# A change to a kernel

A Trainium2 kernel in raw Bass. Each change is traced through the code before it is run; then its result is given, and at the end why.

## The inputs

From the reference program:

~~~python
kernel_name = 'mk_hybrid_d4_jaxref_r8_c36e2b'
~~~

The reference program's inputs, by name, type and shape:

~~~text
L0_attn_a_hidden_states: float32 [2, 1024, 128]
L0_attn_a_Wq: float32 [128, 128]
L0_attn_a_Wk: float32 [128, 128]
L0_attn_a_Wv: float32 [128, 128]
L0_attn_a_Wb: float32 [4, 128]
L0_attn_a_conv_q_w: float32 [128, 4]
L0_attn_a_conv_k_w: float32 [128, 4]
L0_attn_a_conv_v_w: float32 [128, 4]
L0_attn_a_fir_short_filt: float32 [4, 32, 5]
L0_attn_a_fir_long_filt: float32 [4, 32, 64]
L0_attn_a_gate_W1: float32 [128, 144]
L0_attn_a_gate_b1: float32 [128]
L0_attn_a_gate_W2: float32 [4, 128]
L0_attn_a_gate_b2: float32 [4]
L0_attn_a_gate_copy_bias: float32 [4]
L0_attn_a_gate_log_temp: float32 [4]
L0_attn_a_o_norm_w: float32 [32]
L0_attn_a_Wo: float32 [128, 128]
L0_attn_b_W_in: float32 [512, 128]
L0_attn_b_conv_w: float32 [256, 4]
L0_attn_b_conv_b: float32 [256]
L0_attn_b_W_x: float32 [40, 256]
L0_attn_b_W_dt: float32 [256, 8]
L0_attn_b_b_dt: float32 [256]
L0_attn_b_A_log: float32 [256, 16]
L0_attn_b_D: float32 [256]
L0_attn_b_W_out: float32 [128, 256]
L0_ffn_ln_g: float32 [128]
L0_ffn_ln_b: float32 [128]
L0_ffn_abel_w: float32 [128, 128]
L0_ffn_abel_b: float32 [128]
L0_ffn_gate_w_moe: float32 [128, 8]
L0_ffn_gate_b_moe: float32 [8]
L0_ffn_w1: float32 [8, 128, 512]
L0_ffn_b1: float32 [8, 512]
L0_ffn_w2: float32 [8, 512, 128]
L0_ffn_b2: float32 [8, 128]
L0_ffn_gens: float32 [3, 128, 128]
L0_ffn_mix_w: float32 [256, 1]
L0_ffn_mix_b: float32 [1]
L1_attn_a_Wq: float32 [128, 128]
L1_attn_a_Wk: float32 [128, 128]
L1_attn_a_Wv: float32 [128, 128]
L1_attn_a_Wo: float32 [128, 128]
L1_attn_b_w_qk: float32 [128, 128]
L1_attn_b_w_v: float32 [128, 128]
L1_attn_b_w_out: float32 [128, 128]
L1_attn_b_b_out: float32 [128]
L1_attn_b_rotations: float32 [16, 8, 4]
L1_ffn_w1_w: float32 [512, 128]
L1_ffn_w1_s: float32 [512]
L1_ffn_w2_w: float32 [512, 128]
L1_ffn_w2_s: float32 [512]
L1_ffn_h1_w: float32 [512, 512]
L1_ffn_h1_s: float32 [512]
L1_ffn_h2_w: float32 [512, 512]
L1_ffn_h2_s: float32 [512]
L1_ffn_w3_w: float32 [128, 512]
L1_ffn_w3_s: float32 [128]
L2_attn_a_mu0: float32 [128]
L2_attn_a_W_x0: float32 [160, 128]
L2_attn_a_W_x2: float32 [128, 160]
L2_attn_a_x_bias: float32 [5, 128]
L2_attn_a_W_r: float32 [64, 128]
L2_attn_a_W_w1: float32 [64, 128]
L2_attn_a_W_w2: float32 [64, 64]
L2_attn_a_b_w2: float32 [64]
L2_attn_a_W_k: float32 [64, 128]
L2_attn_a_W_v: float32 [128, 128]
L2_attn_a_W_g: float32 [128, 128]
L2_attn_a_bonus: float32 [4, 16]
L2_attn_a_gn_weight: float32 [128]
L2_attn_a_gn_bias: float32 [128]
L2_attn_a_W_o: float32 [128, 128]
L2_attn_b_WQ: float32 [128, 128]
L2_attn_b_WK: float32 [128, 128]
L2_attn_b_WV: float32 [128, 128]
L2_ffn_router_w: float32 [128, 16]
L2_ffn_wg_r: float32 [16, 128, 32]
L2_ffn_wu_r: float32 [16, 128, 32]
L2_ffn_wd_r: float32 [16, 32, 128]
L2_ffn_wg_s: float32 [2, 128, 64]
L2_ffn_wu_s: float32 [2, 128, 64]
L2_ffn_wd_s: float32 [2, 64, 128]
L3_attn_a_queries_weight: float32 [128, 128]
L3_attn_b_Wq: float32 [128, 128]
L3_attn_b_bq: float32 [128]
L3_attn_b_Wk: float32 [128, 128]
L3_attn_b_bk: float32 [128]
L3_attn_b_Wv: float32 [128, 128]
L3_attn_b_bv: float32 [128]
L3_attn_b_Wo: float32 [128, 128]
L3_attn_b_bo: float32 [128]
L3_ffn_Wg: float32 [128, 8]
L3_ffn_W1: float32 [8, 128, 512]
L3_ffn_b1: float32 [8, 512]
L3_ffn_W2: float32 [8, 512, 128]
L3_ffn_b2: float32 [8, 128]
~~~

## The kernel

This version passes the check below. Parts that the changes do not touch are left out, as marked.

~~~python
from contextlib import ExitStack, contextmanager
import numpy as np
import concourse.bass as bass
from concourse import mybir
F32 = mybir.dt.float32
BF16 = mybir.dt.bfloat16
U32 = mybir.dt.uint32
ALU = mybir.AluOpType
ACT = mybir.ActivationFunctionType
AX = mybir.AxisListType
P = 128
D = 128
BATCH = 2
SEQ = 1024
NTOK = BATCH * SEQ
# ... lines 16 to 49 left out
def blk(i, n=BLK):
    return slice(i * n, (i + 1) * n)
# ... lines 52 to 62 left out
def layernorm(k, src, dst, gain=None, shift=None, beside=None):
    nc, PS = k.nc, k.PS
# ... lines 65 to 111 left out
def layernorm_twice(k, src, once, twice, gain, shift, beside=None):
    nc, PS = k.nc, k.PS
# ... lines 114 to 187 left out
def l3_ffn(k):
    nc, PS, W = k.nc, k.PS, k.W
    E, C, ST = 8, 4, CAP // P
    TILES, PAIRS = E * ST, 2 * NTILE
# ... lines 192 to 405 left out
                def take(e):
                    dve.wait_ge(y_ready, e + 1)
                    nc.vector.tensor_tensor(Y[:, e, :, :], PS[:, 4 + e % 2, 0:CAP].rearrange("p (a b) -> p a b", b=D),
                                            W["L3_ffn_b2"][:, e, :].unsqueeze(1).to_broadcast([P, ST, D]), ALU.add).then_inc(y_taken, 1)
# ... lines 410 to 437 left out
def expm_product(k):
    nc, PS, g = k.nc, k.PS, k.W["L0_ffn_gens"]
# ... lines 440 to 443 left out
    with ExitStack() as st:
# ... lines 445 to 447 left out
        SUM = [sb("ex_s0"), sb("ex_s1"), sb("ex_s2")]
# ... lines 449 to 534 left out
def l0_ffn(k):
    nc, PS, W = k.nc, k.PS, k.W
    E, C = 8, 4
    PAIRS, TB = 2 * NTILE, BLK // P
    TILES = 2 * NTOK // P + E - 1
# ... lines 540 to 545 left out
    with ExitStack() as st:
# ... lines 547 to 555 left out
        FIRST, COUNT, FULL = sb("mr_first", [P, E]), sb("mr_count", [P, E]), sb("mr_full", [P, E, NTILE])
        HELD, ENDS, BASE, ONES = sb("mr_held", [P, E]), sb("mr_ends", [P, E]), sb("mr_base", [P, 2, E]), sb("mr_ones", [P, E])
        PAST, OWNER = sb("mr_past", [P, TILES, E]), sb("mr_owner", [P, TILES])
        STEPS = sb("mr_steps", [P, 3, TILES], U32)
# ... lines 560 to 569 left out
        halves = lambda a: a.rearrange("p (a b) -> p a b", b=BLK)
# ... lines 571 to 833 left out
                def take(n):
                    step = nc.values_load(STEPS[0:1, 2, n:n + 1], engines=[mybir.EngineType.DVE], min_val=0, max_val=(E - 1) * D, skip_runtime_bounds_check_because=within)
                    dve.wait_ge(y_ready, n + 1)
                    nc.vector.tensor_tensor(Y[:, n, :], PS[:, 4 + n % 2, 0:P], b2[:, bass.ds(step, D)], ALU.add).then_inc(y_taken, 1)
# ... lines 838 to 885 left out
def l1_ffn(k):
    nc, PS, W = k.nc, k.PS, k.W
    C = 4
    layernorm(k, k.X, k.XN)
    with ExitStack() as st:
        S, HA, HB, G = (k.sbuf(st, "l1f_" + n, [P, C, BLK], F32) for n in ("S", "HA", "HB", "G"))
        UP_BANK = (5, 6, 7, 4)
        with stage(nc, "s_ready", "s_done", "up_ready", "a_done", "h1_ready", "h1_done", "h2_ready", "h2_done", "y_ready", "added") as (block, s_ready, s_done, up_ready, a_done, h1_ready, h1_done, h2_ready, h2_done, y_ready, added):
# ... lines 894 to 907 left out
                def first(b):
                    for c in range(C):
                        pe.wait_ge(s_done, C * b + c + 1)
                        for q in range(C):
                            pe.wait_ge(a_done, C * b + q + 1)
                            mm = nc.tensor.matmul(PS[:, c, :], W["L1_ffn_h1"][:, q, blk(c, P)], HA[:, q, :], start=(q == 0), stop=(q == C - 1))
                        mm.then_inc(h1_ready, 1)
# ... lines 915 to 934 left out
            def _(act):
# ... lines 936 to 941 left out
                def first(b):
                    for c in range(C):
                        act.wait_ge(h1_ready, C * b + c + 1)
                        if b and c == 0:
                            act.wait_ge(h2_ready, C * b)
                        nc.scalar.activation(HB[:, c, :], PS[:, c, :], ACT.Gelu, scale=W["L1_ffn_h1_s"][:, c:c + 1]).then_inc(h1_done, 1)
# ... lines 948 to 975 left out
def l2_ffn(k):
    nc, PS, W = k.nc, k.PS, k.W
    E, C, CUTS = 16, 4, 3
    STEPS, UPS, EARLY = NBLK * C, NBLK * (C + 1), 2 * (C + 1)
    ROWS = CUTS * E
    with ExitStack() as st:
# ... lines 982 to 990 left out
        G = sb("l2f_G", [P, 3, BLK])
# ... lines 992 to 1147 left out
HG = 4
NT = SEQ // P
# ... lines 1150 to 1154 left out
def head_attention(k, pre, causal):
    nc, PS, W = k.nc, k.PS, k.W
    HALF = NT // 2
    if causal:
        first = [(i, 0, min(i + 1, HALF) * P) for i in range(NT)] + [(i, BLK, (i + 1) * P) for i in range(HALF, NT)]
        first.sort()
        spans = [(j, j, NT) for j in range(NT)]
    else:
        first = [(i, max(i - 1, 0) * P, min(i + 2, NT) * P) for i in range(NT)]
# ... lines 1164 to 1176 left out
    SLOTS = 3
# ... lines 1178 to 1181 left out
    RAW = PLACE + SLOPES
    FULL = RAW + 3
# ... lines 1184 to 1190 left out
    with ExitStack() as st:
# ... lines 1192 to 1224 left out
        with ExitStack() as early:
# ... lines 1226 to 1271 left out
            with stage(nc, "proj", "v_proj", "high_done", "rest_done", "mid_done", "low_done", "v_out", "made") as (
# ... lines 1273 to 1318 left out
                def _(dve):
# ... lines 1320 to 1330 left out
                    def take_values(b):
                        dve.wait_ge(v_proj, b + 1)
                        src = PS[:, 6 + b % 2, :].rearrange("p (t h d) -> p t h d", t=HALF, h=16)
# ... lines 1334 to 1366 left out
        PT = sb("at_pt", [P, SLOTS, HG, BLK])
        OT, ON, OC = sb("at_ot", [P, 2, BLK]), sb("at_on", [P, BATCH, NT, P]), sb("at_oc", [P, 2, BLK])
        with stage(nc, "s_ready", "s_maxed", "padded", "m_turned", "own_d", "m_split", "st_ready", "exp_done", "pv_done",
# ... lines 1370 to 1374 left out
            def _(pe):
# ... lines 1376 to 1386 left out
                def score(u, x, t):
# ... lines 1388 to 1397 left out
                    rows = lane_rows(lane, RAW)
# ... lines 1399 to 1401 left out
                def mask(bank, at, kind, lane):
                    rows = lane_rows(lane, 64)
# ... lines 1404 to 1414 left out
                def score_turned(u, x, t):
# ... lines 1416 to 1422 left out
                    rows = lane_rows(lane, FULL)
# ... lines 1424 to 1623 left out
def l2b(k):
    nc, PS, W = k.nc, k.PS, k.W
# ... lines 1626 to 1632 left out
    UNITS, SLOTS = len(units), 3
    with ExitStack() as st:
# ... lines 1635 to 1637 left out
        V = sb("l2b_v", [P, BATCH * NT, P])
        ABOVE = sb("l2b_above", [P, P], BF16)
        Z = sb("l2b_z", [P, 2, HALF, SEQ], BF16)
        PT, SUM = sb("l2b_pt", [P, SLOTS, BLK]), sb("l2b_sum", [P, 2, BLK])
# ... lines 1642 to 1678 left out
        with stage(nc, "scores", "zeroed", "best_done", "own_d", "cut_done", "rows_turned", "rows_ready", "st_ready", "exp_done", "summed", "pv_done", "sum_ready", "log_done", "inverse_done", "scaled", "added") as (
# ... lines 1680 to 1683 left out
            out_bank = lambda u: 5 + u % 2
            @block.tensor
            def _(pe):
# ... lines 1687 to 1728 left out
                for p in range(UNITS + 1):
                    first, second = (asked[p] if p < UNITS else ()), (given[p - 1] if p else ())
# ... lines 1731 to 1774 left out
            def _(dve):
# ... lines 1776 to 1803 left out
                def rows(u):
# ... lines 1805 to 1830 left out
                for p in range(UNITS + 1):
                    first, second = (asked[p] if p < UNITS else ()), (given[p - 1] if p else ())
# ... lines 1833 to 1852 left out
def l3a(k):
    nc, PS, W = k.nc, k.PS, k.W
    with ExitStack() as st:
# ... lines 1856 to 1859 left out
        PT = sb("l3a_pt", [P, 2, 4, 4, P])
        S = sb("l3a_s", [P, P])
        TRI, HB, CMASK, RMASK = sb("l3a_tri", [P, P]), sb("l3a_hb", [P, P]), sb("l3a_cmask", [P, 4, P]), sb("l3a_rmask", [P, 4])
# ... lines 1863 to 1877 left out
        with stage(nc, "km_done", "proj", "q_done", "xm_done", "scored", "masked", "summed", "s_done", "out_ready", "added") as (block, km_done, proj, q_done, xm_done, scored, masked, summed, s_done, out_ready, added):
            @block.tensor
            def _(pe):
# ... lines 1881 to 1885 left out
                def scores(c):
# ... lines 1887 to 1890 left out
                    for s in range(4):
                        for g in range(4):
                            rows = slice(32 * g, 32 * g + 32)
# ... lines 1894 to 1902 left out
                def values(c):
                    pe.wait_ge(masked, 2 * c + 2)
                    pe.wait_ge(xm_done, c + 1)
                    for s in range(4):
                        for g in range(4):
                            rows = slice(32 * g, 32 * g + 32)
# ... lines 1909 to 1947 left out
            def _(dve):
# ... lines 1949 to 1955 left out
                def state(c):
# ... lines 1957 to 1977 left out
def l0b(k):
    nc, PS, W = k.nc, k.PS, k.W
# ... lines 1980 to 1982 left out
    with ExitStack() as st:
# ... lines 1984 to 1994 left out
        U = flat[:, 0:BATCH * 2 * (3 + SEQ)].rearrange("p (s h n) -> p s h n", s=BATCH, h=2)
# ... lines 1996 to 1999 left out
        wide = lambda a: PS[:, a:a + 2, :].rearrange("p a b -> p (a b)")
# ... lines 2001 to 2006 left out
        with stage(nc, "u_ready", "z_ready", "u_kept", "tapped", "z_done", "conv_done", "uc_done", "x_ready", "x_kept", "dt_ready", "abs_done", "exp_done", "ln_done", "rect_done", "dt_done", "b_stored", "own_a", "own_d") as (
# ... lines 2008 to 2049 left out
            def _(act):
                def take(b):
                    s, at = place(b)
                    for h in range(2):
                        act.wait_ge(u_ready, 2 * b + h + 1)
                        nc.scalar.activation(U[:, s, h, 3 + at.start:3 + at.stop], PS[:, 4 * (b % 2) + h, :], ACT.Identity).then_inc(u_kept, 1)
                        nc.scalar.activation(UC[:, s, h, at], PS[:, 4 * (b % 2) + h, :], ACT.Identity, scale=W[pre + "conv_w"][:, h, 3:4], bias=W[pre + "conv_b"][:, h:h + 1]).then_inc(tapped, 1)
                    for h in range(2):
                        act.wait_ge(z_ready, 2 * b + h + 1)
                        nc.scalar.activation(Z[:, s, h, at], PS[:, 4 * (b % 2) + 2 + h, :], ACT.Silu).then_inc(z_done, 1)
# ... lines 2060 to 2132 left out
        with stage(nc, "spread_0", "spread_1", "spread_2", "spread_3", "c_ready", "a_done", "bu_done", "scanned", "hc_done", "y_added", "y_kept", "d_done", "gated", "out_ready", "own_d") as (
# ... lines 2134 to 2183 left out
            def _(act):
                for u in range(UNITS):
                    s, n = u // NS, u % NS
                    for h in range(2):
# ... lines 2188 to 2190 left out
                        nc.scalar.activation(wide(6), DT[:, s, h, :], ACT.Exp, scale=A[:, h, n:n + 1]).then_inc(a_done, 1)
                        if m == 2 * NS:
                            for g in range(2):
                                act.wait_ge(y_added, 2 * NS - 1 + g)
                                nc.scalar.activation(YS[:, g, :], wide(2 * g), ACT.Identity).then_inc(y_kept, 1)
            @block.vector
            def _(dve):
                own = Link(dve, own_d)
                for u in range(UNITS):
                    for h in range(2):
# ... lines 2201 to 2205 left out
                        nc.vector.tensor_tensor_scan(HS, wide(6), BU[:, m % 3, :], 0.0, ALU.mult, ALU.add).then_inc(scanned, 1)
# ... lines 2207 to 2210 left out
                        nc.vector.tensor_tensor(HC[:, m % 3, :], HS, wide(4), ALU.mult).then_inc(hc_done, 1)
                for s in range(BATCH):
                    for h in range(2):
                        if s:
                            dve.wait_ge(y_added, 2 * UNITS - 1 + h)
                        y = wide(2 * h) if s else YS[:, h, :]
# ... lines 2217 to 2222 left out
def head_constants(k, pool, own, out, scale, size=32):
# ... lines 2224 to 2227 left out
def l2a(k):
    nc, PS, W = k.nc, k.PS, k.W
# ... lines 2230 to 2235 left out
    with ExitStack() as st:
# ... lines 2237 to 2239 left out
        V, VB, G = sb("rw_v", [P, NTOK]), sb("rw_vb", [P, NTOK]), sb("rw_g", [P, NTOK])
# ... lines 2241 to 2243 left out
        def rows(at, n):
            return arena[:, at * BLK:(at + n) * BLK]
        XX = rows(0, 10).rearrange("p (a i n) -> p a i n", a=2, i=KINDS)
        DX, XX0, XP, XP5, RU = (rows(10 + 2 * i, 2).rearrange("p (a n) -> p a n", a=2) for i in range(5))
        T64 = k.lnA[0:64, 0:2 * BLK].rearrange("p (a n) -> p a n", a=2)
        VS = [rows(2 * i, 2) for i in range(4)]
        KV = [rows(8 + 2 * i, 2) for i in range(3)]
        SR = [rows(14 + 2 * i, 2) for i in range(2)]
# ... lines 2252 to 2254 left out
        SQ, RS = (rows(2 * i, 2).rearrange("p (a n) -> p a n", a=2) for i in range(2))
        v_rows = nc.dram_tensor("rw_v_rows", (P, NTOK), F32).ap()
        wide = lambda a: PS[:, a:a + 2, :].rearrange("p a b -> p (a b)")
# ... lines 2258 to 2273 left out
        with stage(nc, "dx_done", "xx0_done", "xp_ready", "xp_done", "mu_ready", "mixed", "xx_done", "p_ready", "p_kept", "w2_ready", "e_done", "d_done", "ruk_done", "ho_ready", "vb_done", "stored") as (
# ... lines 2275 to 2283 left out
            def _(pe):
# ... lines 2285 to 2300 left out
                def project(b):
                    for n, (w, i, m) in enumerate((("W_w1", 1, 64), ("W_r2", 0, P), ("W_k2", 2, P), ("W_v", 3, P), ("W_g", 4, P))):
# ... lines 2303 to 2326 left out
            def _(act):
# ... lines 2328 to 2334 left out
                def keep(b):
                    for n, (dst, m, curve) in enumerate(((T64[:, b % 2, :], 64, ACT.Tanh), (RD[0:64, blk(b)], 64, ACT.Identity), (KT[:, blk(b)], 64, ACT.Identity), (V[:, blk(b)], P, ACT.Identity), (G[:, blk(b)], P, ACT.Identity))):
# ... lines 2337 to 2401 left out
        with stage(nc, "spread_0", "spread_1", "spread_2", "spread_3", "k_ready", "k_kept", "d_ready", "r_ready", "kv_done", "scanned", "sr_done", "o_added", "o_kept", "g_done", "own_d") as (
# ... lines 2403 to 2421 left out
            def _(pe):
                def lines(g, bank, part, src, ready):
                    s, h = g // HEADS, g % HEADS
                    for t in range(2):
                        mm = nc.tensor.matmul(PS[:, bank + t, :], SEL[part, h, :], src[:, s * SEQ + t * BLK:s * SEQ + (t + 1) * BLK], start=True, stop=True)
# ... lines 2427 to 2465 left out
            def _(act):
                def keep(g):
# ... lines 2468 to 2470 left out
                    nc.scalar.activation(KS[g % 2], wide(6), ACT.Identity).then_inc(k_kept, 1)
                def collect(s):
                    act.wait_ge(o_added, GROUPS * (s + 1))
                    nc.scalar.activation(O[:, s * SEQ:(s + 1) * SEQ], wide(0), ACT.Identity).then_inc(o_kept, 1)
                keep(0)
                keep(1)
                for s in range(BATCH):
                    nc.scalar.activation(G[:, s * SEQ:(s + 1) * SEQ], G[:, s * SEQ:(s + 1) * SEQ], ACT.Silu).then_inc(g_done, 1)
# ... lines 2479 to 2485 left out
            def _(dve):
# ... lines 2487 to 2489 left out
                for u in range(UNITS):
# ... lines 2491 to 2495 left out
                    nc.vector.tensor_tensor_scan(SS[u % 2], wide(2), KV[u % 3], 0.0, ALU.mult, ALU.add).then_inc(scanned, 1)
# ... lines 2497 to 2500 left out
                    nc.vector.tensor_tensor(SR[u % 2][:, 1:], SS[u % 2][:, 0:SEQ - 1], wide(4)[:, 1:], ALU.mult).then_inc(sr_done, 1)
                dve.wait_ge(sr_done, UNITS)
        with stage(nc, "centered", "squared", "var_ready", "log_done", "root_done", "normed", "gated", "y_ready", "added") as (
# ... lines 2504 to 2546 left out
            def _(dve):
                def norm(b):
# ... lines 2549 to 2551 left out
                    nc.vector.scalar_tensor_tensor(out=O[:, blk(b)], in0=O[:, blk(b)], scalar=W[pre + "gn_bias"], in1=G[:, blk(b)], op0=ALU.add, op1=ALU.mult).then_inc(gated, 1)
# ... lines 2553 to 2561 left out
def l0a(k):
    nc, PS, W = k.nc, k.PS, k.W
    pre = "L0_attn_a_"
    CH, CHUNKS = 32, BLK // 32
    TURNS = NTOK // 64
    PADC, PADV = 3, 64
    PIECE, SLOTS = 4, 4
# ... lines 2569 to 2571 left out
    with ExitStack() as st:
# ... lines 2573 to 2575 left out
        UP, UPI, EYE = (sb("dl_" + n, [P, CH]) for n in ("up", "upi", "eye"))
# ... lines 2577 to 2580 left out
        ARENA = sb("dl_arena", [P, 27264])
        def part(at, *shape):
            n = int(np.prod(shape))
            v = ARENA[:, at:at + n]
            if len(shape) == 2:
                v = v.rearrange("p (a b) -> p a b", a=shape[0])
            if len(shape) == 3:
                v = v.rearrange("p (a b c) -> p a b c", a=shape[0], b=shape[1])
            return v
        MU = part(0, 2, NTOK)
        KA = part(4096, 2, NTOK)
        KBQ = part(8192, 2, NTOK)
        KK = part(12288, NTOK)
        VP = part(14336, 2, PADV + SEQ)
        XW = part(16512, TURNS, P)
        TAKEN = part(26752, 2, 2 * P)
# ... lines 2597 to 2606 stand in the diff
        QI = part(16512, 2, 2, PADC + SEQ)
        ROOT, VB = part(24704, 2, BLK), part(24704 + 2 * BLK, BLK)
        WV, TAPS = part(24704 + 3 * BLK, 4, P), part(26752, 4, P)
        BETA, SQ2 = (k.lnA[:, n * 2 * BLK:(n + 1) * 2 * BLK].rearrange("p (a b) -> p a b", a=2) for n in range(2))
        POW = k.lnA[:, :].rearrange("p (a b c) -> p a b c", a=2, b=2)
        PT = ARENA[:, 20608:20608 + 4096].rearrange("p (a b c d) -> p a b c d", a=2, b=2, c=2)
        def V(u):
            return VP[:, u // 2, PADV + u % 2 * BLK:PADV + (u % 2 + 1) * BLK]
        def layer_constants(pool, own):
            head_constants(k, pool, own, HS_[:, :], 1.0)
            own(pool.memset(HMASK[:, :], 1.0))
            own(pool.affine_select(out=HMASK[:, :], in_=HMASK[:, :], compare_op=ALU.is_ge, fill=0.0, base=0, pattern=[[-32, 4]], channel_multiplier=1))
            own(pool.affine_select(out=HMASK[:, :], in_=HMASK[:, :], compare_op=ALU.is_ge, fill=0.0, base=31, pattern=[[32, 4]], channel_multiplier=-1))
            def corner(dst, src):
                for h in range(4):
                    own(pool.tensor_copy(dst[blk(h, 32), :], src[blk(h, 32), blk(h, 32)]))
# ... lines 2623 to 2636 left out
        with stage(nc, "exp_done", "taps_spread", "p_ready", "in_done", "beta_done", "v_done", "tap_done", "silu_done", "squared", "sum_ready", "log_done", "root_done", "norm_done", "own_d") as (block, exp_done, taps_spread, p_ready, in_done, beta_done, v_done, tap_done, silu_done, squared, sum_ready, log_done, root_done, norm_done, own_d):
# ... lines 2638 to 2640 left out
            def _(pe):
                def project(u):
# ... lines 2643 to 2647 left out
                    def values():
# ... lines 2649 to 2652 left out
                        for j in (3, 2, 1, 0):
                            first = 0 if u % 2 else 3 - j
                            at = u * BLK - (3 - j)
                            mm = nc.tensor.matmul(PS[:, bank + 2, first:BLK], WV[:, j, :], k.XN[:, at + first:at + BLK], start=(j == 3), stop=(j == 0))
# ... lines 2657 to 2686 left out
            def _(act):
# ... lines 2688 to 2699 left out
                def silu(u):
                    for n, dst in enumerate((Q[:, blk(u)], KK[:, blk(u)])):
                        act.wait_ge(tap_done, CONVS * u + 6 + n + 1)
                        nc.scalar.activation(dst, dst, ACT.Silu).then_inc(silu_done, 1)
                def square(u):
                    for n, src in enumerate((Q, KK)):
# ... lines 2706 to 2708 left out
                        nc.scalar.activation(SQ2[:, n, :], src[:, blk(u)], ACT.Square).then_inc(squared, 1)
# ... lines 2710 to 2735 left out
            def _(dve):
                own = Link(dve, own_d)
                def conv(u):
                    w = W[pre + "conv"]
                    for j in range(4):
                        for n, dst in enumerate((Q[:, blk(u)], KK[:, blk(u)])):
# ... lines 2742 to 2749 left out
                def norm(u):
                    q, kk, kb = Q[:, blk(u)], KK[:, blk(u)], KB[:, blk(u)]
# ... lines 2752 to 2758 left out
                    nc.vector.transpose(VC[:, blk(u)], VB[:, :]).then_inc(norm_done, 1)
# ... lines 2760 to 2762 left out
                    nc.vector.transpose(KC[:, blk(u)], kk).then_inc(norm_done, 1)
                    dve.wait_ge(norm_done, NORMS * u + 4)
                    nc.vector.transpose(KBC[:, blk(u)], kb).then_inc(norm_done, 1)
# ... lines 2766 to 2778 left out
                own(nc.vector.tensor_tensor(TMP4[:, :], TMP4[:, :], HMASK[:, :], ALU.mult))
                own(nc.vector.tensor_reduce(CB[:, 4:5], TMP4[:, :], AX.X, ALU.add))
                own(nc.vector.tensor_tensor(TMP4[:, :], W[pre + "copy_bias"], HMASK[:, :], ALU.mult))
                own(nc.vector.tensor_reduce(CB[:, 3:4], TMP4[:, :], AX.X, ALU.add))
                own(nc.vector.tensor_tensor(TMP4[:, :], W[pre + "b2"], EYE[:, 0:4], ALU.mult))
                own(nc.vector.tensor_reduce(CB[:, 0:1], TMP4[:, :], AX.X, ALU.add))
                own(nc.vector.scalar_tensor_tensor(out=CB[:, 3:4], in0=CB[:, 3:4], scalar=DECAY, in1=EYE[:, 3:4], op0=ALU.mult, op1=ALU.mult))
                own(nc.vector.scalar_tensor_tensor(out=CB[:, 0:1], in0=CB[:, 0:1], scalar=CB[:, 3:4], in1=CB[:, 4:5], op0=ALU.add, op1=ALU.mult))
                norm(0)
                for u in range(1, NBLK):
                    if u + 1 < NBLK:
# ... lines 2790 to 2799 stand in the diff
            pair, second = order(u) // 2, order(u) % 2
            return pair * 2 * sum(table) + 2 * sum(table[:s]) + second * table[s] + table[s]
        with stage(nc, "made", "fixed", "copied", "turned", "window_done", "slot0_in", "slot1_in", "slot2_in", "slot3_in", "ks_ready", "s_done", "o_taken", "fir_ready", "fir_done", "stored0", "stored1", "back_in") as (block, made, fixed, copied, turned, window_done, slot0_in, slot1_in, slot2_in, slot3_in, ks_ready, s_done, o_taken, fir_ready, fir_done, stored0, stored1, back_in):
            slot_in = (slot0_in, slot1_in, slot2_in, slot3_in)
# ... lines 2804 to 2816 stand in the diff
                    if g >= SLOTS:
                        sp.wait_ge(fir_ready, g // 2 - 1)
                    sp.dma_start(RING[:, g % SLOTS, :, :], k.ins["fir_bank"][:, blk(g, PIECE * P)].rearrange("p (a b) -> p a b", a=PIECE)).then_inc(slot_in[g % SLOTS], 16)
                def store(i):
                    sp.wait_ge(fir_done, i + 1)
                    sp.dma_start(filtered[2 * i:2 * i + 2, :, :].rearrange("g p n -> p g n"), TAKEN[:, i % 2, :].rearrange("p (g n) -> p g n", g=2)).then_inc(stored[i % 2], 16)
                for g in range(SLOTS):
                    load(g)
                for i in range(2 * STEPS):
                    for g in (2 * i + SLOTS, 2 * i + SLOTS + 1):
# ... lines 2827 to 2829 left out
                for parity in stored:
                    sp.wait_ge(parity, 16 * STEPS)
                sp.wait_ge(fixed, 4 * sum(ON_DVE))
                sp.wait_ge(copied, 4 * sum(ON_ACT))
                for h in range(4):
                    sp.dma_start(FIR[rows[h], :, :, :].rearrange("g b a t -> g b (a t)"), filtered[:, rows[h], :].rearrange("g b n -> g b n")).then_inc(back_in, 16)
                sp.wait_ge(back_in, 16 * 4)
            @block.tensor
            def _(pe):
                def single(bank, left, right, n=CH):
                    for c in range(CHUNKS):
                        for h in rows:
                            mm = nc.tensor.matmul(PS[h, bank, blk(c, CH)], left[h, blk(c, CH)], right[h, blk(c, CH)], start=True, stop=True)
                    mm.then_inc(made, 1)
                def double(bank, left, right):
                    for c in range(CHUNKS):
                        for h in rows:
                            out = wide(bank)[h, blk(c, 2 * CH)].rearrange("p (a b) -> p a b", a=2)
# ... lines 2848 to 2856 stand in the diff
                    elif u % 2:
# ... lines 2858 to 2869 stand in the diff
                        double(lo, pt[:, 1, 1, :], MU[:, :, blk(u)])
                    else:
                        double(lo, pw[:, 1, :], KA[:, :, blk(u)])
                def windows(s):
                    if s >= 2:
                        pe.wait_ge(window_done, s - 1)
                    for j in range(4):
                        b = 4 * s + j
# ... lines 2878 to 2955 stand in the diff
                def take(i):
# ... lines 2957 to 2972 stand in the diff
                    return x[:, :].unsqueeze(1).to_broadcast([P, CHUNKS, CH])
# ... lines 2974 to 3031 stand in the diff
        EXP, MX = part(24704, 4, 4, 4), part(24768, 4, 4)
        WGT = part(24784, 4, 4, 4)
        with stage(nc, "sq_done", "s_ready", "msq_done", "st_done", "sta_done", "h_ready", "h_done", "l_ready", "lt_done", "t_ready", "shifted", "exp_done", "w_done", "b_ready", "wt_done", "x_ready", "x_taken", "o_done", "o2_done", "r_ready", "ln_done", "rr_done", "or_done", "y_ready", "y_done", "own_d") as (block, sq_done, s_ready, msq_done, st_done, sta_done, h_ready, h_done, l_ready, lt_done, t_ready, shifted, exp_done, w_done, b_ready, wt_done, x_ready, x_taken, o_done, o2_done, r_ready, ln_done, rr_done, or_done, y_ready, y_done, own_d):
            t64 = lambda x: x.rearrange("p (b t) -> p b t", t=64)
            TILES = BLK // P
            def source(u, n):
                return (FS[:, blk(u, 8), :], FL[:, blk(u, 8), :], t64(OD[:, blk(u)]), t64(V(u)))[n]
            LT4 = LT[:, :].rearrange("p (c t) -> p c t", t=P)
            logit = PS[:, 6, :].rearrange("p (c h j) -> p c h j", c=TILES, h=4)[:, :, :, 0:4]
            spread4 = lambda x: x[:, :, :].unsqueeze(3).to_broadcast([P, TILES, 4, 4])
# ... lines 3042 to 3236 left out
def l1b(k):
    nc, PS, W = k.nc, k.PS, k.W
    pre = "L1_attn_b_"
    NHEAD, NHASH, NBIN, HALF = 8, 8, 16, NT // 2
    ROUND = 1.5 * 2.0 ** 29
    UNITS, ITEMS, OWN_SLOTS = 2 * BATCH, HG * NT, 4
    MROW = 96
    with ExitStack() as st:
# ... lines 3245 to 3248 left out
        chunks = nc.dram_tensor("ls_chunks", (2 * BATCH, 2, 16, SEQ), BF16).ap()
# ... lines 3250 to 3265 left out
        def load(sp, u):
            b, r, s = u // 2, u % 2, u % 2
            tokens = blk(b, SEQ)
            for p, (qp, kp) in enumerate(PAIRS[16]):
                rows = slice(16 * p, 16 * p + 16)
                sp.dma_start(QX[rows, s, :, :], parts[0, qp, 64 * r:64 * r + 64, tokens].rearrange("(g d) t -> d g t", g=HG)).then_inc(LOADED[s], 16)
                sp.dma_start(KX[rows, s, :, :], parts[1, kp, 64 * r:64 * r + 64, tokens].rearrange("(g d) t -> d g t", g=HG)).then_inc(LOADED[s], 16)
        with ExitStack() as early:
# ... lines 3274 to 3314 left out
            with stage(nc, "q_ready", "q_done", "v_ready", "v_kept", "r_ready", "eq_done", "coded", "cd_done", "oh_done", "turned", "oht_kept", "squared", "sum_ready", "clamped", "root_done", "rk_done", "rk_wide", "spread_ready",
# ... lines 3316 to 3374 left out
                def _(act):
                    def take(b):
                        act.wait_ge(q_ready, b + 1)
                        if b >= 2:
                            act.wait_ge(r_ready, HALF * (b - 1))
                            act.wait_ge(kn_done, b - 1)
                        nc.scalar.activation(QC[:, b % 2, :], PS[:, 0, :], ACT.Identity).then_inc(q_done, 1)
                    def high(m, src):
                        if m >= 4:
                            act.wait_ge(STORED[m % 4], 48)
                        nc.scalar.activation(CUT3[:, m % 4, 0, :], src, ACT.Identity).then_inc(high_done, 1)
# ... lines 3386 to 3388 left out
                    for T in range(NTILE + 4):
                        b = T // HALF
                        if T == 0:
                            take(0)
# ... lines 3393 to 3459 left out
                def _(dve):
                    own = Link(dve, own_d)
                    def rest(m, src):
# ... lines 3463 to 3465 left out
                        nc.vector.tensor_tensor(REST[:, m % 2, :], src, CUT3[:, m % 4, 0, :], ALU.subtract).then_inc(rest_done, 1)
# ... lines 3467 to 3519 left out
        PT = [own_slots[:, n, :] for n in range(OWN_SLOTS)] + [k.XN[:, 0:SEQ], k.XN[:, SEQ:NTOK], k.lnA[:, 0:SEQ], k.lnA[:, SEQ:NTOK]]
        SLOTS = len(PT)
# ... lines 3522 to 3524 left out
        with stage(nc, "scanned", "base_ready", "based", "val_done", "bin_ready", "rows_ready", "rows_done", "away", "kh_done", "shifted", "qh_done", "s_ready", "pen_done", "s_free", "m_turned", "m_split",
# ... lines 3526 to 3530 left out
            wide = lambda bank: PS[:, bank:bank + 2, :].rearrange("p a n -> p (a n)")
            hashed = lambda n: (n // 8, (n % 8) // 2, n % 2)
            @block.tensor
            def _(pe):
# ... lines 3535 to 3558 left out
                def score(u, x):
# ... lines 3560 to 3577 left out
                    nc.tensor.matmul(PS[:, bank + i // HALF, blk(i % HALF, P)], I200[:, :], SELF[:, :], start=False, stop=True, skip_group_check=True).then_inc(s_ready, 1)
# ... lines 3579 to 3773 left out
            def _(sp):
# ... lines 3775 to 3782 left out
                def spread_chunks(u, pair):
                    sp.wait_ge(CHUNKED[pair], 16 * u)
                    for hh in range(2):
                        src = chunks[u, pair, 8 * hh:8 * hh + 8, :].unsqueeze(1).to_broadcast([8, NBIN, SEQ])
# ... lines 3787 to 3940 left out
    at = 0
# ... lines 3942 to 4008 left out
def program(nc, ins, out, first=0, last=16):
# ... lines 4010 to 4019 left out
        k.PS = st.enter_context(nc.psum_tensor("PS", [P, 8, BLK], F32))
# ... lines 4021 to 4121 left out
    bank = np.zeros((P, P, P), np.float32)
# ... lines 4123 to 4143 left out
        at = 0
# ... lines 4145 to 4163 left out
~~~

## The check

Each version is built for the chip and then run in the instruction-level simulator with its race detector on. The run must end, and the outputs must be finite and agree with the reference within bounds. A version can fail by a data race, a semaphore race, a deadlock, NaN or inf, wrong values, a read of memory that it has not written, or a refusal by the build. The simulator fills memory that was never written with NaN and refuses most reads of bytes that still belong to an earlier tile. The race detector takes semaphore waits and drains, with what follows from them, as order. Queue order serves between TensorE's matmuls and transposes, except in the row-tile case below; on another engine it does not order a compute instruction's write after an earlier compute instruction's read, whatever the distance. It also counts as data races, when nothing orders them, two engines on one PSUM bank and 32-partition quadrant, reads included; two matmuls from different row tiles of one tiling mode into one bank and quadrant; and two Pool instructions in which different Q7 cores both read or both write the same 16 partitions, the cores being counted from each operand's start partition. A wait on an engine's compute instruction covers its earlier compute instructions. Most reads of SBUF or PSUM bytes last written under another tensor's name are refused, padding included.

## Change 1, to the kernel above

~~~diff
--- before.py
+++ after.py
@@ -2597,10 +2597,10 @@
         RING = part(24704, SLOTS, PIECE, P)
         SQUARE = part(24704, P)
         KBC, VC = MU[:, 0, :], MU[:, 1, :]
-        M, U = KBC, VC
+        OD, U = KBC, VC
         KC, AT = KA[:, 0, :], KA[:, 1, :]
         KB, Q = KBQ[:, 0, :], KBQ[:, 1, :]
-        G, OD, S = Q, KB, KK
+        M, G, S = KB, Q, KK
         FIR = part(20608, TURNS, 2, 64)
         FL, FS = FIR[:, :, 0, :], FIR[:, :, 1, :]
         filtered = nc.dram_tensor(pre + "filtered", (TURNS, P, P), F32).ap()
@@ -2790,10 +2790,11 @@
                         conv(u + 1)
                     norm(u)
         STEPS = 8
-        PRODUCTS = (1, 1, 2, 2, 2, 1, 1, 1)
-        ON_DVE = (4, 1, 2, 2, 1, 1, 0, 2)
+        ON_DVE = (4, 1, 2, 2, 2, 1, 0, 2)
         ON_ACT = (0, 1, 1, 1, 1, 0, 2, 0)
+        ONE_EACH = (1,) * STEPS
         NSTATE = SEQ // CH
+        LATER = 8
         def order(u):
             return 2 * (u % 2) + u // 2
         def upto(table, u, s):
@@ -2804,13 +2805,10 @@
             stored = (stored0, stored1)
             wide = lambda a: PS[:, a:a + 2, :].rearrange("p a b -> p (a b)")
             rows = [slice(32 * h, 32 * h + 32) for h in range(4)]
-            state = PS[:, 7, 0:2 * CH]
             chunk = lambda b, n: slice(b * SEQ + n * CH, b * SEQ + (n + 1) * CH)
-            OUT, GROUP = 128, 4
-            def out_bank(i):
-                return 7 if i < CHUNKS // GROUP else i % 2
-            def out_at(i):
-                return OUT if i < CHUNKS // GROUP else 0
+            firs_at = lambda n: (n - LATER,) if 0 <= n - LATER < 2 * STEPS else ()
+            def carried(n):
+                return PS[:, 4 + n % 2, 0:4 * CH].rearrange("p (b a i) -> p b a i", b=2, a=2)
             @block.sync
             def _(sp):
                 def load(g):
@@ -2848,9 +2846,9 @@
                             mm = nc.tensor.matmul(out, left[h, blk(c, CH)], right[h, :, blk(c, CH)], start=True, stop=True)
                     mm.then_inc(made, 1)
                 def build(u, s):
-                    lo, hi = 3 * (u // 2), 3 * (u // 2) + 2
+                    lo = 2 * (u // 2)
                     pw, pt = POW[:, u // 2], PT[:, u // 2]
-                    n = s - 1
+                    old = (s - 1) % 2
                     if s:
                         pe.wait_ge(fixed, upto(ON_DVE, u, s - 1))
                         pe.wait_ge(copied, upto(ON_ACT, u, s - 1))
@@ -2858,12 +2856,10 @@
                         pe.wait_ge(fixed, upto(ON_DVE, u - 1, STEPS - 1))
                     if s == 0:
                         double(lo, KK[:, blk(u)], KBQ[:, :, blk(u)])
+                    elif s == 1:
+                        single(lo, pw[:, 0, :], pt[:, 0, 0, :])
                     elif s <= 4:
-                        single(hi, pt[:, n % 2, 0, :], pw[:, n % 2, :])
-                        if s in (2, 3):
-                            double(lo, pw[:, n % 2, :], pt[:, n % 2, :, :])
-                        elif s == 4:
-                            single(lo, pw[:, n % 2, :], pt[:, n % 2, 1, :])
+                        double(lo, pw[:, old, :], pt[:, old, :, :])
                     elif s == 5:
                         single(lo, pw[:, 0, :], pt[:, 0, 1, :])
                     elif s == 6:
@@ -2878,78 +2874,72 @@
                         at = b % (TURNS // 2) * 64
                         mm = nc.tensor.transpose(PS[:, 6 + s % 2, blk(j, P)], VP[:, b // (TURNS // 2), at:at + P], k.ident[:, :])
                     mm.then_inc(turned, 1)
-                def outputs(n):
-                    i = n // GROUP
-                    if n % GROUP == 0 and i:
-                        if i < CHUNKS // GROUP:
-                            pe.wait_ge(o_taken, i)
-                        elif i >= CHUNKS // GROUP + 2:
-                            pe.wait_ge(o_taken, i - 1)
+                def corrections(n):
+                    if n % CHUNKS == 0:
+                        pe.wait_ge(fixed, upto(ON_DVE, 2 + n // CHUNKS, STEPS - 1))
+                        pe.wait_ge(copied, upto(ON_ACT, 2 + n // CHUNKS, STEPS - 1))
+                    if n >= 2:
+                        pe.wait_ge(o_taken, n - 1)
                     for b in range(2):
-                        at = out_at(i) + b * GROUP * CH + n % GROUP * CH
                         for h in rows:
-                            mm = nc.tensor.matmul(PS[h, out_bank(i), at:at + CH], U[h, chunk(b, n)], AT[h, chunk(b, n)], start=True, stop=(n == 0), skip_group_check=True)
-                        if n:
-                            for h in rows:
-                                mm = nc.tensor.matmul(PS[h, out_bank(i), at:at + CH], S[h, chunk(b, n)], G[h, chunk(b, n)], start=False, stop=True, skip_group_check=True)
+                            mm = nc.tensor.matmul(carried(n)[h, b, :, :], U[h, chunk(b, n)], KA[h, :, chunk(b, n)], start=(b == 0), stop=(n == 0), skip_group_check=True)
                     return mm
                 def chain(n):
-                    if n % CHUNKS == 0:
-                        pe.wait_ge(fixed, upto(ON_DVE, 2 + n // CHUNKS, STEPS - 1))
-                    if n == 0:
-                        pe.wait_ge(window_done, STEPS)
-                    else:
-                        pe.wait_ge(s_done, n)
-                    if n and n <= CHUNKS:
-                        outputs(n - 1)
+                    pe.wait_ge(s_done, n)
                     for b in range(2):
                         for h in rows:
-                            mm = nc.tensor.matmul(state[h, blk(b, CH)], KC[h, chunk(b, n)], U[h, chunk(b, n)], start=True, stop=(n == 0), skip_group_check=True)
-                        if n:
-                            for h in rows:
-                                mm = nc.tensor.matmul(state[h, blk(b, CH)], M[h, chunk(b, n)], S[h, chunk(b, n)], start=False, stop=True, skip_group_check=True)
+                            mm = nc.tensor.matmul(carried(n)[h, b, :, :], S[h, chunk(b, n)], KBQ[h, :, chunk(b, n)], start=False, stop=True, skip_group_check=True)
                     mm.then_inc(ks_ready, 1)
-                    if n > CHUNKS:
-                        outputs(n - 1)
+                    if n + 1 < NSTATE:
+                        corrections(n + 1)
+                def first():
+                    corrections(0).then_inc(ks_ready, 1)
+                    corrections(1)
                 def fir(i):
                     if i == 0:
                         pe.wait_ge(window_done, STEPS)
-                    else:
-                        pe.wait_ge(fir_done, i)
+                    if i >= 2:
+                        pe.wait_ge(fir_done, i - 1)
                     for g in (2 * i, 2 * i + 1):
                         pe.wait_ge(slot_in[g % SLOTS], 16 * (g // SLOTS + 1))
                         for c in range(PIECE):
-                            mm = nc.tensor.matmul(PS[rows[c], 6, blk(g % 2, P)], XW[:, :, c * 32 + g], RING[:, g % SLOTS, c, :], start=True, stop=True)
+                            mm = nc.tensor.matmul(PS[rows[c], 6 + i % 2, blk(g % 2, P)], XW[:, :, c * 32 + g], RING[:, g % SLOTS, c, :], start=True, stop=True)
                     mm.then_inc(fir_ready, 1)
                 for s in range(STEPS):
                     build(0, s)
                     build(2, s)
                     windows(s)
                 for s in range(STEPS):
-                    build(1, s)
-                    chain(2 * s)
-                    fir(2 * s)
-                    build(3, s)
-                    chain(2 * s + 1)
-                    fir(2 * s + 1)
-                for n in range(CHUNKS, NSTATE - 1):
+                    for half, u in enumerate((1, 3)):
+                        n = 2 * s + half
+                        build(u, s)
+                        if n:
+                            chain(n)
+                        else:
+                            first()
+                        for i in firs_at(n):
+                            fir(i)
+                for n in range(CHUNKS, NSTATE):
                     chain(n)
-                pe.wait_ge(s_done, NSTATE - 1)
-                outputs(NSTATE - 2)
-                outputs(NSTATE - 1).then_inc(ks_ready, 1)
+                    for i in firs_at(n):
+                        fir(i)
             @block.scalar
             def _(act):
                 def copy(u, s):
-                    lo, hi = 3 * (u // 2), 3 * (u // 2) + 2
-                    pw = POW[:, u // 2]
-                    first = upto(PRODUCTS, u, s) - PRODUCTS[s] + 1
-                    if s in (1, 2, 3, 4):
-                        act.wait_ge(made, first)
-                        nc.scalar.activation(pw[:, s % 2, :], PS[:, hi, :], ACT.Identity).then_inc(copied, 1)
+                    lo = 2 * (u // 2)
+                    pw, pt = POW[:, u // 2], PT[:, u // 2]
+                    if s in (0, 5, 7):
+                        return
+                    act.wait_ge(made, upto(ONE_EACH, u, s))
+                    if s == 1:
+                        nc.scalar.activation(pt[:, 1, 0, :], PS[:, lo, :], ACT.Identity).then_inc(copied, 1)
+                        return
+                    halves = wide(lo).rearrange("p (c a i) -> p c a i", a=2, i=CH)
                     if s == 6:
-                        act.wait_ge(made, first)
                         for a, out in enumerate((pw[:, 1, :], U[:, blk(u)])):
-                            nc.scalar.activation(out.rearrange("p (c i) -> p c i", i=CH), wide(lo).rearrange("p (c a i) -> p c a i", a=2, i=CH)[:, :, a, :], ACT.Identity, scale=0.5).then_inc(copied, 1)
+                            nc.scalar.activation(out.rearrange("p (c i) -> p c i", i=CH), halves[:, :, a, :], ACT.Identity, scale=0.5).then_inc(copied, 1)
+                    else:
+                        nc.scalar.activation(pt[:, s % 2, 0, :].rearrange("p (c i) -> p c i", i=CH), halves[:, :, 0, :], ACT.Identity).then_inc(copied, 1)
                 def window(s):
                     act.wait_ge(turned, s + 1)
                     nc.scalar.activation(XW[:, 4 * s:4 * s + 4, :], PS[:, 6 + s % 2, :].rearrange("p (a b) -> p a b", a=4), ACT.Identity).then_inc(window_done, 1)
@@ -2957,16 +2947,19 @@
                     act.wait_ge(fir_ready, i + 1)
                     if i >= 2:
                         act.wait_ge(stored[i % 2], 16 * (i // 2))
-                    nc.scalar.activation(TAKEN[:, i % 2, :], PS[:, 6, 0:2 * P], ACT.Identity).then_inc(fir_done, 1)
+                    nc.scalar.activation(TAKEN[:, i % 2, :], PS[:, 6 + i % 2, 0:2 * P], ACT.Identity).then_inc(fir_done, 1)
                 for s in range(STEPS):
                     copy(0, s)
                     copy(2, s)
                     window(s)
                 for s in range(STEPS):
-                    copy(1, s)
-                    take(2 * s)
-                    copy(3, s)
-                    take(2 * s + 1)
+                    for half, u in enumerate((1, 3)):
+                        copy(u, s)
+                        for i in firs_at(2 * s + half):
+                            take(i)
+                for n in range(CHUNKS, NSTATE):
+                    for i in firs_at(n):
+                        take(i)
             @block.vector
             def _(dve):
                 def m(x):
@@ -2974,58 +2967,47 @@
                 def c3(x):
                     return x.rearrange("p (c i) -> p c i", i=CH)
                 def fix(u, s):
-                    lo = 3 * (u // 2)
+                    lo = 2 * (u // 2)
                     pw, pt = POW[:, u // 2], PT[:, u // 2]
-                    first = upto(PRODUCTS, u, s) - PRODUCTS[s] + 1
                     half = lambda a: wide(lo).rearrange("p (c a i) -> p c a i", a=2, i=CH)[:, :, a, :]
+                    if s == 6:
+                        return
+                    if s == 1:
+                        dve.wait_ge(copied, upto(ON_ACT, u, 1))
+                        nc.vector.transpose(pw[:, 1, :], pt[:, 1, 0, :]).then_inc(fixed, 1)
+                        return
+                    dve.wait_ge(made, upto(ONE_EACH, u, s))
                     if s == 0:
-                        dve.wait_ge(made, first)
                         nc.vector.tensor_tensor(c3(pt[:, 0, 0, :]), half(0), m(UP), ALU.mult).then_inc(fixed, 1)
                         dve.wait_ge(fixed, upto(ON_DVE, u, 0) - 3)
                         nc.vector.transpose(pw[:, 0, :], pt[:, 0, 0, :]).then_inc(fixed, 1)
                         nc.vector.tensor_tensor(c3(AT[:, blk(u)]), half(1), m(UPI), ALU.mult).then_inc(fixed, 1)
                         nc.vector.tensor_tensor(c3(pt[:, 1, 1, :]), c3(pt[:, 0, 0, :]), m(EYE), ALU.add).then_inc(fixed, 1)
-                        return
-                    if s == 6:
-                        return
-                    if s == 1:
-                        dve.wait_ge(copied, upto(ON_ACT, u, 1))
-                        nc.vector.transpose(pt[:, 1, 0, :], pw[:, 1, :]).then_inc(fixed, 1)
-                        return
-                    dve.wait_ge(made, first + (1 if s <= 4 else 0))
-                    if s in (2, 3):
-                        nc.vector.tensor_copy(c3(pt[:, s % 2, 0, :]), half(0)).then_inc(fixed, 1)
+                    elif s <= 4:
+                        dve.wait_ge(copied, upto(ON_ACT, u, s))
+                        nc.vector.transpose(pw[:, s % 2, :], pt[:, s % 2, 0, :]).then_inc(fixed, 1)
                         nc.vector.tensor_tensor(c3(pt[:, s % 2, 1, :]), c3(pt[:, 1 - s % 2, 1, :]), half(1), ALU.add).then_inc(fixed, 1)
-                    elif s in (4, 5):
-                        nc.vector.tensor_tensor(pt[:, s % 2, 1, :], pt[:, 1 - s % 2, 1, :], PS[:, lo, :], ALU.add).then_inc(fixed, 1)
+                    elif s == 5:
+                        nc.vector.tensor_tensor(pt[:, 1, 1, :], pt[:, 0, 1, :], PS[:, lo, :], ALU.add).then_inc(fixed, 1)
                     else:
                         nc.vector.scalar_tensor_tensor(out=c3(M[:, blk(u)]), in0=half(0), scalar=-1.0, in1=m(EYE), op0=ALU.mult, op1=ALU.add).then_inc(fixed, 1)
                         nc.vector.tensor_tensor(c3(G[:, blk(u)]), c3(Q[:, blk(u)]), half(1), ALU.subtract).then_inc(fixed, 1)
                 def carry(n):
                     dve.wait_ge(ks_ready, n + 1)
-                    if n % GROUP == 0 and 0 < n <= CHUNKS:
-                        outs(n // GROUP - 1)
-                    s = S.rearrange("p (b t) -> p b t", b=2)[:, :, blk(n + 1, CH)]
-                    nc.vector.tensor_copy(s, state.rearrange("p (b t) -> p b t", b=2)).then_inc(s_done, 1)
-                    if n % GROUP == 1 and n > CHUNKS + 1:
-                        outs(n // GROUP - 1)
-                def outs(i):
-                    o = OD.rearrange("p (b t) -> p b t", b=2)[:, :, blk(i, GROUP * CH)]
-                    src = PS[:, out_bank(i), out_at(i):out_at(i) + 2 * GROUP * CH]
-                    nc.vector.tensor_copy(o, src.rearrange("p (b t) -> p b t", b=2)).then_inc(o_taken, 1)
+                    if n + 1 < NSTATE:
+                        s = S.rearrange("p (b t) -> p b t", b=2)[:, :, blk(n + 1, CH)]
+                        nc.vector.transpose(s, carried(n)[:, :, 0, :]).then_inc(s_done, 1)
+                    nc.vector.tensor_copy(OD.rearrange("p (b t) -> p b t", b=2)[:, :, blk(n, CH)], carried(n)[:, :, 1, :]).then_inc(o_taken, 1)
                 for s in range(STEPS):
                     fix(0, s)
                     fix(2, s)
                 for s in range(STEPS):
-                    fix(1, s)
-                    carry(2 * s)
-                    fix(3, s)
-                    carry(2 * s + 1)
-                for n in range(CHUNKS, NSTATE - 1):
+                    for half, u in enumerate((1, 3)):
+                        fix(u, s)
+                        carry(2 * s + half)
+                for n in range(CHUNKS, NSTATE):
                     carry(n)
-                dve.wait_ge(ks_ready, NSTATE)
-                outs(NSTATE // GROUP - 1)
-        POWERS = ARENA[:, 0:8192].rearrange("p (a b c d) -> p a b c d", a=2, b=2, c=4)
+        POWERS = ARENA[:, 2048:10240].rearrange("p (a b c d) -> p a b c d", a=2, b=2, c=4)
         SQ, AB = POWERS[:, 0], POWERS[:, 1]
         H1, PR = part(10240, 4, BLK), part(12288, 4, BLK)
         STA, LT, MSQ, OM, O, O2, RR, WT = (part(16512 + n * BLK, BLK) for n in range(8))
~~~

### Trace

1. The hunks, in order.
- Aliases: `OD` moves to `KBC` (ARENA 0:2048) and `M` to `KB` (8192:10240). `U`, `G` and `S` stay.
- Tables: `PRODUCTS` gives way to `ONE_EACH`, `ON_DVE[4]` becomes 2, and `LATER = 8` is added.
- `state`, `out_bank` and `out_at` go. `carried(n)` is bank 4+n%2, columns 0:128. `firs_at` is new.
- `build`: `lo` is 0 or 2, with one product per step.
- `outputs` becomes `corrections`, `chain` accumulates onto it, and `first` is new. `fir` uses banks 6 and 7. Semaphores: `ks_ready`, `s_done`, `o_taken`, `fir_done`.
- `copy` writes `pt[.., 0]`, and `take` reads bank 6+i%2.
- `fix` transposes into `pw`. `carry` transposes PSUM into `S` and copies `OD`.
- `POWERS` moves to 2048:10240.

2. Counts. `fix` increments `fixed` 4, 1, 2, 2, 2, 1, 0, 2 times for s = 0..7, which equals `ON_DVE` (sum 14). `copy` increments `copied` 0, 1, 1, 1, 1, 0, 2, 0 times, which equals `ON_ACT` (sum 6). Each `build` calls one `single` or `double`, so `made` rises once per step. SP's final waits, 56 and 24, are the totals reached.

3. Banks in `build`. Units 0 and 1 use banks 0–1, units 2 and 3 use banks 2–3. At s = 2..4 ACT reads half 0 and DVE reads half 1 of the same banks. Can they overlap? The Trainium skill, "PSUM — Partial Sum Buffer", says two readers on one bank and quadrant collide. `dve.wait_ge(copied, upto(ON_ACT, u, s))` stands before the DVE read: for u=0, s=2 it is 0+2·1+0+1 = 3, the third copy, (0,2). Steps 0, 5 and 7 are read by DVE only, steps 1 and 6 by ACT only. The next `build` waits on both `fixed` and `copied` for s−1, so the banks are free when PE writes them.

4. SBUF reuse in `pt` and `pw`. ACT at s=2 overwrites `pt[:, 0, 0]`, which DVE read at s=0 and PE read at s=1. ACT waits on `made` for (u,2), and that build waited on `fixed` for (u,1), which covers DVE's earlier reads. DVE writes `pt[:, s%2, 1]`, which it read itself at s−1. The chain `fixed` → PE → `made` orders that write. Unit 1 reuses unit 0's buffers behind `pe.wait_ge(fixed, upto(ON_DVE, u - 1, STEPS - 1))`.

5. Values in `build`, with T = `pt[0,0]` and `pw[0]` = Tᵀ per 32-block. s=1 gives `pw0ᵀ·pt00` = T², stored in `pt[1,0]`, and its transpose goes to `pw[1]`. These are the contents the old code left. s=2 gives [T⁴, T²(I+T)]. s=4 uses `old` = 1 and gives T¹⁶ in `pt[0,0]`, so `pw[0]` = (T¹⁶)ᵀ, which s=5 needs. The sums in `pt[.,1]` are as before.

6. Values in the chain. The old state was KCᵀU + MᵀS. Now `carried[b,0]` = UᵀKC + SᵀM, its transpose, and `carry` transposes each 32×32 block back into `S`. `carried[b,1]` = UᵀAT + SᵀG is the old output. `KBQ[h, :, chunk]` is [M, G] under the new aliases. For n=0 there is no `chain`, so chunk 0 of `S` is never read as state.

7. Written-bits. `corrections` has `start=(b == 0)` for each quadrant `h`. The same PSUM page says such a start clears the bits of the whole bank on the quadrant written, and that a later group on disjoint columns overwrites. So b=1, on columns 64:128, overwrites. `chain(n)` then adds onto both groups. Does another start hit that bank in between? `corrections(n+1)` goes to the other bank, `build` stays in 0–3 and `fir` in 6–7, so none does. Each row tile `h` writes its own quadrant, so no two row tiles share a bank and quadrant.

8. Chain trips.
- n=0: `corrections(0)` waits on `fixed` 28 and `copied` 12 and raises `ks_ready` to 1. `corrections(1)` fills the unused bank 5. `carry(0)` reads bank 4.
- n=1: `chain(1)` waits on `s_done` 1 and raises `ks_ready` to 2. `corrections(2)` writes bank 4 after `o_taken` 1, the last read of `carry(0)`.
- n=15: `build(3,7)` and `chain(15)` run, then `corrections(16)` waits on `fixed` 56 and `o_taken` 15. DVE's order is `carry(14)`, `fix(3,7)`, `carry(15)`, and `fix(3,7)` needs only `made` 32, issued earlier. There is no cycle.
- n=31: `chain(31)` waits on `s_done` 31, the total from `carry(0..30)`. `carry(31)` waits on `ks_ready` 32, also the total.

9. New aliases. `OD` overwrites `KBC`, which s=6 reads at `blk(u)`. Chunks 0–15 lie in blocks 0 and 2, read in the first loop and covered by `ks_ready` 1, whose matmul comes later on PE. Chunks 16–31 are written from `carry(16)` on, after `build(3,6)`. `M` overwrites `KB[:, blk(u)]` at s=7, and `KB` is read only at s=0 of the same unit. `carry(15)` writes `S` chunk 16 over `KK`, last read by `build(1,0)` and `build(3,0)`, both ahead of `chain(15)`. All 32 chunks of `OD` are written.

10. Removed wait. The old `chain(0)` waited on `window_done` because `state` sat in bank 7. The chain has left that bank. `fir(0)` keeps `pe.wait_ge(window_done, STEPS)`, which also frees bank 7 for `fir(1)`.

11. `fir`. `firs_at` yields i = 0..15 at n = 8..23 on both PE and ACT. `fir(2)` rewrites bank 6 after `fir_done` 1, which is `take(0)`. `fir(15)` waits for 14, which is `take(13)` on bank 7. `load(4)` waits on `fir_ready` 1, and `take(i)` waits for `store(i−2)`. Each wait points to a lower i. Lines 2827 to 2829 of the SP loop are left out. The DMA into `FIR`, which overlaps `PT`, follows `fixed` 56 and `copied` 24, after the last reads of `pt`.

12. `POWERS` at 2048:10240 covers `U`, `KA` and `M`, all dead in the last stage. It ends where `H1` begins and leaves `OD` at 0:2048 intact. The body of that stage is left out.

13. Legality of `nc.vector.transpose(s, carried(n)[:, :, 0, :])`: an fp32 PSUM source of shape [128, 2, 32] into SBUF of the same shape. VectorE may read PSUM, there is one PSUM input, and both block sides are 32. The Trainium skill, "DMA: Bandwidth & Descriptors", lists the DVE transpose as SBUF to SBUF in 32×32 blocks. Whether a PSUM source or a three-dimensional pattern is refused, the Trainium skill does not say. This stays open and rests on the builder.

14. Forecast. The printed lines give matching counts, separated banks and the same algebra, and no fault follows from them. The riskiest new access is `corrections(n+1)` restarting a bank that `carry(n−1)` reads, closed by `pe.wait_ge(o_taken, n - 1)`. The remaining doubt is a refusal of the PSUM-source transpose in step 13. The version is expected to pass.

Verdict before the run: it passes the check (chance of passing: 74 in 100).

### Result

The version passed the check. It also gave the right result on a Trainium2 chip.

## Why change 1 passed

A near version failed with a data race:

~~~text
PsumBankConflict: PSUM bank conflict (core 0): Activation READ(PS) and the earlier DVE READ(PS) both use PSUM bank 0, partitions 0-31, and nothing orders them: the earlier instruction is DVE instruction #123 and engine Activation is only synchronized with DVE instructions through #121.
Prior Instruction I-3841 : DVE TensorTensor wait:S[made]>=5 out=[dt.float32@dl_arena_44_set+21120:[[27264, 128], [1, 512]]] in=[dt.float32@dl_arena_44_set+22144:[[27264, 128], [1, 512]], dt.float32@PS_set+32:[[4096, 128], [64, 16], [1, 32]]] op=AluOpType.add  update:S[fixed]++1
[cut]
~~~

From that version to this one (the hunks that bear on the fault; 4 others are left out):

~~~diff
--- before.py
+++ after.py
@@ -2985,7 +2985,7 @@
                         nc.vector.tensor_tensor(c3(pt[:, 1, 1, :]), c3(pt[:, 0, 0, :]), m(EYE), ALU.add).then_inc(fixed, 1)
                     elif s <= 4:
-                        nc.vector.tensor_tensor(c3(pt[:, s % 2, 1, :]), c3(pt[:, 1 - s % 2, 1, :]), half(1), ALU.add).then_inc(fixed, 1)
                         dve.wait_ge(copied, upto(ON_ACT, u, s))
                         nc.vector.transpose(pw[:, s % 2, :], pt[:, s % 2, 0, :]).then_inc(fixed, 1)
+                        nc.vector.tensor_tensor(c3(pt[:, s % 2, 1, :]), c3(pt[:, 1 - s % 2, 1, :]), half(1), ALU.add).then_inc(fixed, 1)
                     elif s == 5:
                         nc.vector.tensor_tensor(pt[:, 1, 1, :], pt[:, 0, 1, :], PS[:, lo, :], ALU.add).then_inc(fixed, 1)
~~~

The weakest place is `fix` at s = 2..4. Before the change ACT read bank `hi` and DVE read the banks at `lo`, so the two engines never shared a bank at these steps. Now ACT reads `halves[:, :, 0, :]` and DVE reads `half(1)`, both from `wide(lo)`. The Trainium skill, "PSUM — Partial Sum Buffer", states that two engines on one bank and quadrant collide, reads against reads and disjoint columns included. The message applies the same rule.

`dve.wait_ge(copied, upto(ON_ACT, u, s))` keeps it right, because it now stands ahead of the add that reads `half(1)`. For u=0, s=2 the count is 3, reached when `copy(0, 2)` completes.

The near version had that add above the wait. The message's I-3841 is this add. `made`>=5 is `upto(ONE_EACH, 0, 2)`, 21120 is `pt[:, 0, 1, :]` (20608 + 512), 22144 is `pt[:, 1, 1, :]` (20608 + 1536), and offset 32 in PS is `half(1)`. The Activation instruction is not printed. It is likely `copy(0, 2)`, which is released by the same `made` value of 5, so both reads of bank 0 could start together. The near version with only this reordering was not run.

The trace in hindsight. Step 3 decided it: it found the shared banks and the `copied` wait, count 3. Step 14 ranked the `o_taken` wait as the riskiest place, while the near version broke at step 3's.

Step 4 is false for s=2: "which it read itself at s−1". At s=1 DVE reads only `pt[:, 1, 0, :]`, so the claim holds for s = 3, 4, 5.

The result settles step 13: the build accepted the transpose from PSUM, and the chip gave the right result. Step 11 rested partly on left-out SP lines, and "all dead" in step 12 on the left-out last stage.

To carry over. When a change makes ScalarE and VectorE read different columns of one matmul result in the same PSUM bank, check that one engine's read stands after a wait on the other's completion. A shared wait on the matmul's semaphore releases both readers together.
